# A change to a kernel

A Trainium2 kernel in raw Bass. Each change is traced through the code before it is run; then its result is given, and at the end why.

## The inputs

From the reference program:

~~~python
kernel_name = 'mk_decoder_postln_d4_seqx_r8_7c8a6e'
~~~

The reference program's inputs, by name, type and shape:

~~~text
x: float32 [32, 128, 128]
ctx_512: float32 [32, 77, 64]
L0_attn_Wq: float32 [128, 128]
L0_attn_Wk: float32 [128, 128]
L0_attn_Wv: float32 [128, 128]
L0_attn_Wo: float32 [128, 128]
L0_xattn_Wq: float32 [128, 128]
L0_xattn_bq: float32 [128]
L0_xattn_Wk: float32 [64, 128]
L0_xattn_bk: float32 [128]
L0_xattn_Wv: float32 [64, 128]
L0_xattn_bv: float32 [128]
L0_ffn_Wfc_s: float32 [128, 512]
L0_ffn_bfc_s: float32 [512]
L0_ffn_Wproj_s: float32 [512, 128]
L0_ffn_bproj_s: float32 [128]
L0_ffn_Wr: float32 [128, 8]
L0_ffn_Wfc: float32 [8, 128, 512]
L0_ffn_bfc: float32 [8, 512]
L0_ffn_Wproj: float32 [8, 512, 128]
L0_ffn_bproj: float32 [8, 128]
L1_attn_Wq: float32 [4, 128, 128]
L1_attn_Wk: float32 [4, 128, 128]
L1_attn_Wv: float32 [4, 128, 128]
L1_attn_Wo: float32 [4, 128, 128]
L1_attn_bo: float32 [4, 128]
L1_attn_ln1_g: float32 [4, 128]
L1_attn_ln1_b: float32 [4, 128]
L1_attn_W1: float32 [4, 128, 512]
L1_attn_b1: float32 [4, 512]
L1_attn_W2: float32 [4, 512, 128]
L1_attn_b2: float32 [4, 128]
L1_attn_ln2_g: float32 [4, 128]
L1_attn_ln2_b: float32 [4, 128]
L1_xattn_Wq: float32 [128, 128]
L1_xattn_Wkv: float32 [256, 64]
L1_xattn_Wo: float32 [128, 128]
L1_ffn_gate_w: float32 [8, 128]
L1_ffn_gate_b: float32 [8]
L1_ffn_w0: float32 [8, 256, 128]
L1_ffn_b0: float32 [8, 256]
L1_ffn_w1: float32 [8, 256, 128]
L1_ffn_b1: float32 [8, 256]
L1_ffn_w2: float32 [8, 128, 256]
L1_ffn_b2: float32 [8, 128]
L2_attn_Wq: float32 [128, 128]
L2_attn_bq: float32 [128]
L2_attn_Wk: float32 [128, 128]
L2_attn_bk: float32 [128]
L2_attn_Wv: float32 [128, 128]
L2_attn_bv: float32 [128]
L2_attn_Wo: float32 [128, 128]
L2_attn_bo: float32 [128]
L2_xattn_ln1_g: float32 [128]
L2_xattn_ln1_b: float32 [128]
L2_xattn_ln2_g: float32 [128]
L2_xattn_ln2_b: float32 [128]
L2_xattn_a1_wq: float32 [16, 128, 32]
L2_xattn_a1_wk: float32 [16, 128, 32]
L2_xattn_a1_wv: float32 [16, 128, 32]
L2_xattn_a1_li1_w: float32 [512, 128]
L2_xattn_a1_li1_b: float32 [128]
L2_xattn_a1_lnx_g: float32 [128]
L2_xattn_a1_lnx_b: float32 [128]
L2_xattn_a1_lny_g: float32 [128]
L2_xattn_a1_lny_b: float32 [128]
L2_xattn_a1_ln3_g: float32 [128]
L2_xattn_a1_ln3_b: float32 [128]
L2_xattn_a1_li2_w: float32 [128, 512]
L2_xattn_a1_li2_b: float32 [512]
L2_xattn_a1_li3_w: float32 [512, 128]
L2_xattn_a1_li3_b: float32 [128]
L2_xattn_a2_wq: float32 [16, 128, 32]
L2_xattn_a2_wk: float32 [16, 64, 32]
L2_xattn_a2_wv: float32 [16, 64, 32]
L2_xattn_a2_li1_w: float32 [512, 128]
L2_xattn_a2_li1_b: float32 [128]
L2_xattn_a2_lnx_g: float32 [128]
L2_xattn_a2_lnx_b: float32 [128]
L2_xattn_a2_lny_g: float32 [64]
L2_xattn_a2_lny_b: float32 [64]
L2_xattn_a2_ln3_g: float32 [128]
L2_xattn_a2_ln3_b: float32 [128]
L2_xattn_a2_li2_w: float32 [128, 512]
L2_xattn_a2_li2_b: float32 [512]
L2_xattn_a2_li3_w: float32 [512, 128]
L2_xattn_a2_li3_b: float32 [128]
L2_ffn_weight: float32 [128, 128]
L3_attn_W_q: float32 [128, 128]
L3_attn_b_q: float32 [128]
L3_attn_W_k: float32 [128, 128]
L3_attn_b_k: float32 [128]
L3_attn_W_v: float32 [128, 128]
L3_attn_b_v: float32 [128]
L3_attn_W_o: float32 [128, 128]
L3_attn_b_o: float32 [128]
L3_attn_rel_k_table: float32 [5, 8]
L3_attn_rel_v_table: float32 [5, 8]
L3_xattn_Wq: float32 [128, 128]
L3_xattn_bq: float32 [128]
L3_xattn_Wk: float32 [64, 128]
L3_xattn_bk: float32 [128]
L3_xattn_Wv: float32 [64, 128]
L3_xattn_bv: float32 [128]
L3_ffn_Wq: float32 [128, 128]
L3_ffn_Wk: float32 [128, 128]
L3_ffn_Wv: float32 [128, 128]
L3_ffn_Wo: float32 [128, 128]
L3_ffn_bo: float32 [128]
L3_ffn_Wr: float32 [128, 8]
L3_ffn_We1: float32 [8, 128, 512]
L3_ffn_be1: float32 [8, 512]
L3_ffn_We2: float32 [8, 512, 128]
L3_ffn_be2: float32 [8, 128]
L3_ffn_ln1_g: float32 [128]
L3_ffn_ln1_b: float32 [128]
L3_ffn_ln2_g: float32 [128]
L3_ffn_ln2_b: float32 [128]
~~~

## The kernel

This version passes the check below. Parts that the changes do not touch are left out, as marked.

~~~python
from contextlib import ExitStack
import concourse.bass as bass
from concourse import mybir
F32 = mybir.dt.float32
BF16 = mybir.dt.bfloat16
ALU = mybir.AluOpType
ACT = mybir.ActivationFunctionType
AX_X = mybir.AxisListType.X
P = 128
BATCH = 32
CTX_LEN, CTX_DIM = 77, 64
CHAINS = 2
PER = 4
GROUP = CHAINS * PER
TOK = PER * P
# ... lines 16 to 22 left out
def small_entries():
    out = []
    for n in ("Wq", "Wqs", "Wk", "Wks", "Wv", "Wo"):
        out.append(("L0_attn_" + n, 128))
# ... lines 27 to 30 left out
    for i in range(DEPTH):
        out += [(f"L1_{i}_{n}", 1) for n in ("bo", "ln1_g", "ln1_b", "ln2_g", "ln2_b", "b2")]
        out.append((f"L1_{i}_b1", 4))
    out += [("L1_xattn_Wq", 128), ("L1_xattn_Wk", 128), ("L1_xattn_Wv", 128), ("L1_xattn_Wo", 128)]
# ... lines 35 to 40 left out
    for a in ("L2_a1_", "L2_a2_"):
        out += [(a + n, 1) for n in ("lnx_g", "lnx_b", "lny_g", "lny_b", "ln3_g", "ln3_b", "li1_b", "li3_b")]
        out.append((a + "li2_b", 4))
    out.append(("L2_ffn_W", 128))
    out += [("L3_rel_k", 3), ("L3_rel_v", 3)]
    out += [("L3_ffn_W" + n, 128) for n in "qkvo"]
    out += [("L3_ffn_bo", 1), ("L3_ffn_Wr", EXPERTS), ("L3_ffn_b1", 4 * EXPERTS), ("L3_ffn_b2", EXPERTS),
# ... lines 48 to 52 left out
def pieces():
    out = []
    def piece(name, user, entries, label, key, tail=()):
        out.append(dict(name=name, user=user, entries=entries, freed=(label, key, tail)))
# ... lines 57 to 70 left out
    return out
def columns(entries):
    at, out = 0, {}
    for name, n in entries:
        out[name] = (at, n)
        at += n
    return out, at
# ... lines 78 to 84 stand in the diff
                        rope=False, rel=False, kv=None, kv_after=None, bias=False, bo=None, post=False,
                        linear=False, wipes=False, wiped=None) | k)
        return ("residual", name)
    def xattn(name, after):
        seq.append(dict(kind="xattn", name=name, src="x", after=after))
        return ("residual", name)
    def mlp(name, src, after, res, dst, adds, **k):
        seq.append(dict(kind="mlp", name=name, src=src, after=after, res=res, dst=dst, adds=adds) | k)
        return ("residual", name)
    def moe(name, src, after, **k):
        seq.append(dict(kind="moe", name=name, src=src, after=after) | k)
        return ("residual", name)
# ... lines 97 to 109 stand in the diff
        e = mlp(n + "_mlp", "hn", e, "y", "u" if last else "y", ["x"] if last else [],
# ... lines 111 to 122 stand in the diff
    e = mlp("L2_a1_mlp", "hn", e, "z", "y", ["y"], W1="L2_a1_li2", b1="L2_a1_li2_b", W2="L2_a1_li3", b2="L2_a1_li3_b")
    e = norm("L2_ln2", "y", e, "y", g="L2_ln2")
    e = norm("L2_a2_lnx", "y", e, "hn", g="L2_a2_lnx")
    c = norm("L2_a2_lny", "ctx", ("ctx_loaded", ""), "yc", g="L2_a2_lny", rows=CTX_DIM, cols=CTOK,
             behind="L2_a2_lnx")
    e = mha("L2_a2", "hn", e, "y", "z", D=32, nk=CTX_LEN, kv="yc", kv_after=c, bo="L2_a2_li1_b", wipes=True)
    e = norm("L2_a2_ln3", "z", e, "hn", g="L2_a2_ln3")
    e = mlp("L2_a2_mlp", "hn", e, "z", "u", ["y", "x"], W1="L2_a2_li2", b1="L2_a2_li2_b", W2="L2_a2_li3",
# ... lines 131 to 144 stand in the diff
    return seq, e
SEQ, LAST = sequence()
STOP_AFTER = None
def segments(seq):
    out, norms, prev = [], [], None
    for st in seq:
        if st["kind"] == "norm":
            norms.append(st)
            continue
        out.append(dict(norms=norms, stage=st, prev=prev))
        st["hooks"] = (0, 0, 0, 0) if st.get("D") == 32 else (0, 0, 1)
        norms, prev = [], st
    out.append(dict(norms=norms, stage=None, prev=prev))
# ... lines 158 to 163 left out
def close(seg):
    return seg["prev"] and seg["prev"]["kind"] in ("xattn", "linear")
def crossing(seg, first, second):
# ... lines 167 to 170 left out
    else:
# ... lines 172 to 175 left out
        if seg["stage"] and seg["stage"]["kind"] == "mha":
# ... lines 177 to 179 left out
class Events:
    def __init__(self, nc, ctx, known):
        self.known, self.counts, self.seen = known, {}, {}
        labels = sorted({label for label, _ in known})
        self.sems = {label: ctx.enter_context(nc.semaphore(label)) for label in labels}
        self.make = lambda label: ctx.enter_context(nc.semaphore(label))
# ... lines 186 to 194 left out
    def have(self, label, key):
        assert not self.known or (label, key) in self.known, (label, key)
        return self.sem(label), self.known.get((label, key), 1)
class Banks:
    def __init__(self, psum, rings):
        self.psum, self.rings, self.n, self.tenant, self.place = psum, rings, {}, {}, {}
    def take(self, ring, tile, freed_by):
        i = self.rings[ring][self.n.get(ring, 0) % len(self.rings[ring])]
        self.n[ring] = self.n.get(ring, 0) + 1
        before = self.tenant.get(i)
        self.tenant[i] = freed_by
        self.place[tile] = self.psum[i]
        return self.psum[i], before
    def where(self, tile):
        return self.place[tile]
def decoder(nc, io, known):
# ... lines 211 to 213 left out
    for i, p in enumerate(stream):
# ... lines 215 to 219 left out
    seq, end = SEQ, LAST
    if STOP_AFTER is not None:
        seq = SEQ[:[st["name"] for st in SEQ].index(STOP_AFTER) + 1]
# ... lines 223 to 226 left out
    with ExitStack() as ctx:
        def sb(name, shape, dt=F32):
            return ctx.enter_context(nc.sbuf_tensor(name, shape, dt))
        psum = [ctx.enter_context(nc.psum_tensor(f"bank{i}", [P, 512], F32)) for i in range(8)]
        banks = Banks(psum, {"flow": range(8), "scores": (0, 1, 2, 3), "turned": (4, 5), "attend": (6,), "wide": (7,),
# ... lines 232 to 234 left out
        def W(name, rows=P):
            if name in small_at:
                o, n = small_at[name]
                return small[0:rows, o:o + n]
            slot, o, n = big_at[name]
            return slots[slot][0:rows, o:o + n]
        ident = sb("ident", [P, P])
        identb = sb("identb", [P, P], BF16)
        center = sb("center", [P, P])
        average = sb("average", [P, P])
        center64 = sb("center64", [CTX_DIM, CTX_DIM])
        average64 = sb("average64", [CTX_DIM, CTX_DIM])
        mask = {k: sb("mask_" + k, [P, P], BF16) for k in ("causal", "far")}
        after_mask = sb("after_mask", [P, P])
        eps = {1e-5: sb("eps5", [P, 1]), 1e-6: sb("eps6", [P, 1])}
        tern = sb("tern", [P, P])
        tern_neg = sb("tern_neg", [P, P])
# ... lines 252 to 257 stand in the diff
            B[n] = [sb(f"{n}{c}", [P, TOK]) for c in C]
        B["ctx"] = [sb(f"ctx{c}", [CTX_DIM, CTOK]) for c in C]
        B["yc"] = [B["z"][c][0:CTX_DIM, 0:CTOK] for c in C]
        B["rs"] = part = B["part"]
        gb = B["sq"]
        B["o"] = B["q"]
        silu = [(B["hn"][c], B["hn2"][c]) for c in C]
# ... lines 265 to 294 left out
        gtmp = [sb(f"gtmp{c}", [P, 8, PER, EXPERTS]) for c in C]
        gcol = [sb(f"gcol{c}", [P, 8, PER]) for c in C]
        px = [part[c][:, 0:CTOK].rearrange("p (s k) -> p s k", s=PER) for c in C]
        pxT = [km[c][:, :, 0, :] for c in C]
        vx = [qd[c][:, 0:TOK].rearrange("p (s f) -> p s f", s=PER) for c in C]
        xcol = [sb(f"xcol{c}", [P, 3, PER]) for c in C]
        w_small = ctx.enter_context(nc.semaphore("w_small"))
# ... lines 302 to 307 stand in the diff
            def _(sp):
                sp.dma_start(small[:], io["w_small"]).then_inc(w_small, 16)
            @block.gpsimd
            def _(pool):
                n = 0
                for t, value in [(ident, 0.0), (identb, 0.0), (after_mask, 1.0)] + [(m, 0.0) for m in mask.values()]:
                    nc.gpsimd.memset(t[:], value).then_inc(cleared, 1)
# ... lines 315 to 330 left out
                for i in range(2):
                    nc.gpsimd.memset(rowmax[i][:], 0.0)
            @block.vector
            def _(dve):
                step = [0]
                def link(ins):
                    step[0] += 1
# ... lines 338 to 343 stand in the diff
                dve.wait_ge(shaped, 1)
                nc.vector.tensor_scalar(center[:], ident[:], -1.0 / P, None, ALU.add)
                link(nc.vector.tensor_scalar(center64[:], ident[0:CTX_DIM, 0:CTX_DIM], -1.0 / CTX_DIM, None, ALU.add))
                dve.wait_ge(w_small, 16)
                w = W("L2_ffn_W")
                nc.vector.tensor_copy(gpick[:], W("gate_pick").unsqueeze(2).to_broadcast([P, EXPERTS, P]))
                link(nc.vector.tensor_reduce(tcol[:, 0:1], w, AX_X, ALU.add, apply_absolute_value=True))
                nc.vector.tensor_scalar(rel_col[:, 0:3], W("L3_rel_k"), W("L3_attn_bk"), None, ALU.add)
# ... lines 352 to 358 stand in the diff
                link(nc.vector.tensor_scalar(tcol[:, 2:3], tcol[:, 1:2], 0.5, None, ALU.mult))
# ... lines 360 to 371 stand in the diff
        ev = Events(nc, ctx, known)
        made, have = ev.made, ev.have
        def input_of(after, c):
            label, name = after
            return have(label + (str(c) if label.endswith("_loaded") else ""), (name, c))
        def cols(ap, s):
            return ap[:, s * P:(s + 1) * P]
# ... lines 379 to 382 left out
        def masked_keys(st, c, j):
            rows, nk = 64 if st["D"] == 16 else P, st["nk"]
            keys = B["k"][c][0:rows, 0:PER * nk].rearrange("p (s t) -> p s t", s=PER)
            return km[c][0:rows, :, j, 0:nk], keys, W("mask16" if st["D"] == 16 else "mask8", rows)[:, j:j + 1]
        def output_step(c):
            return min((c + 1) * PER + 2, GROUP + 1)
        segs = segments(seq)
        def norm_rings(seg, c, i):
            if c == 0 and i == 0:
                return ("scores", "scores") if seg["prev"]["kind"] == "mha" else ("flow", "flow")
            if seg["stage"] and seg["stage"]["kind"] == "mha":
# ... lines 394 to 401 left out
        def weight(st, n):
            return W(f"{st['name']}_W{n}", CTX_DIM if st["kv"] and n in "kv" else P)
        with nc.Fori(0, BATCH // GROUP) as g:
            with nc.Block() as block:
                @block.tensor
                def _(pe):
                    def arrived(piece):
                        pe.wait_ge(*have(f"weights{slot_of[piece]}", piece))
                    def bank(tile, freed_by, kind="flow"):
                        b, before = banks.take(kind, tile, freed_by)
                        if before is not None:
                            pe.wait_ge(*have(*before))
                        return b
                    idle = [0]
                    def warm(n, ring="flow"):
                        idle[0] += 1
                        b = bank(("warm", idle[0]), None, ring)
                        for _ in range(n):
                            nc.tensor.matmul(b[:], identb[:], mask["causal"][:].unsqueeze(1).to_broadcast([P, 4, P]),
# ... lines 421 to 426 stand in the diff
                                         B[st["src"]][c][0:rows, 0:w],
                                         start=True, stop=True).then_inc(*made("centred", (n, c)))
                    def variance(st, c, ring):
                        n, rows, w = st["name"], st.get("rows", P), st.get("cols", TOK)
                        b = bank(("variance", n, c), ("log_var", (n, c)), ring)
                        pe.wait_ge(*have("squared", (n, c)))
                        nc.tensor.matmul(b[0:rows, 0:w], (average if rows == P else average64)[:],
                                         B["sq"][c][0:rows, 0:w],
                                         start=True, stop=True).then_inc(*made("variance", (n, c)))
                    def rows_of(st, n, c, src, w, rows, nk, width, ring="flow"):
                        b = bank(("v_raw", n, c), ("v", (n, c)), ring)
                        for s in S:
                            out = b[0:nk, s * width:(s + 1) * width]
                            ins = nc.tensor.matmul(out, src[0:rows, s * nk:(s + 1) * nk], w, start=True, stop=True)
                        ins.then_inc(*made("v_raw", (n, c)))
                    def mha_head(st, c):
# ... lines 443 to 446 left out
                        src = B[st["src"]][c]
                        pe.wait_ge(*input_of(st["after"], c))
                        kv, rows = src, P
                        if st["kv"]:
                            kv = B[st["kv"]][c]
                            rows = P if st["kv"] == "hn2" else CTX_DIM
                            pe.wait_ge(*input_of(st["kv_after"], c))
                        if c == 0 and (D == 32 or st["linear"]):
                            arrived(n + "_qkv" if D == 32 else n)
                        if D == 32:
                            for t in range(4):
                                b = bank(("q_raw", n, c, t), ("q", (n, c, t)), ring)
                                nc.tensor.matmul(b[:, 0:TOK], W(n + "_wq")[:, t * P:(t + 1) * P], src[:],
                                                 start=True, stop=True).then_inc(*made("q_raw", (n, c, t)))
                                b = bank(("k_raw", n, c, t), (k_copied(c), (n, c, t)), ring)
                                nc.tensor.matmul(b[:, 0:PER * nk], W(n + "_wk", rows)[:, t * P:(t + 1) * P],
                                                 kv[:], start=True, stop=True).then_inc(*made("k_raw", (n, c, t)))
                                b = bank(("v_raw", n, c, t), ("v", (n, c, t)), "wide" if c else ring)
                                nc.tensor.matmul(b[0:nk, 0:512], kv[0:rows, t * nk:(t + 1) * nk], W(n + "_wv", rows),
# ... lines 466 to 468 left out
                        M = 64 if D == 16 else P
                        for which in ("q", "qs", "k", "ks") if st["rope"] else ("q", "k"):
                            b = bank((which + "_raw", n, c),
                                     ("near_prod", (n, c)) if st["rel"] and which == "k" else (which, (n, c)), ring)
                            rhs, N = (kv, PER * nk) if which[0] == "k" else (src, TOK)
# ... lines 474 to 476 left out
                        rows_of(st, n, c, kv, weight(st, "v"), rows, nk, P, "wide" if c else ring)
                        if st["rel"]:
                            b = bank(("vT_raw", n, c), ("vT", (n, c)), "attend" if c else ring)
                            nc.tensor.matmul(b[:, 0:TOK], weight(st, "v"), src[:],
                                             start=True, stop=True).then_inc(*made("vT_raw", (n, c)))
                        if st["linear"]:
                            b = bank(("lin_raw", n, c), ("lin_shift", (n, c)), "attend" if c else ring)
                            for s in S:
                                ins = nc.tensor.matmul(cols(b, s), cols(src, s), W(n + "_Wlin"), start=True, stop=True)
# ... lines 486 to 499 left out
                    def mha(st, second, then):
                        n, nk, D = st["name"], st["nk"], st["D"]
                        J = per_block(st)
# ... lines 503 to 565 left out
                        def turn_spread(t):
# ... lines 567 to 571 left out
                            M = 64 if D == 16 else P
# ... lines 573 to 606 left out
                        def output(c):
                            if D == 32 and c == 0:
                                arrived(n + "_out")
                            b = bank(("proj", n, c), ("residual", (n, c)), "attend" if c else "turned")
# ... lines 611 to 641 left out
                    def xattn_head(st, c):
                        n = st["name"]
                        pe.wait_ge(*input_of(st["after"], c))
                        pe.wait_ge(*input_of(("ctx_loaded", ""), c))
# ... lines 646 to 649 left out
                        nc.tensor.matmul(b[:, 0:CTOK], W(n + "_Wk", CTX_DIM), B["ctx"][c][:], start=True,
                                         stop=True).then_inc(*made("k_raw", (n, c)))
                        rows_of(st, n, c, B["ctx"][c], W(n + "_Wv", CTX_DIM), CTX_DIM, CTX_LEN, P)
                        yield
                    def xattn(st, second, then):
# ... lines 655 to 674 left out
                        for c in C:
                            b = bank(("xout", n, c), ("residual", (n, c)))
# ... lines 677 to 682 left out
                    def mlp(st, second, then):
                        n = st["name"]
                        def up(c, m):
                            b = bank(("hid_raw", n, c, m), ("hid", (n, c, m)))
                            nc.tensor.matmul(b[:, 0:TOK], W(st["W1"])[:, m * P:(m + 1) * P], B[st["src"]][c][:],
                                             start=True, stop=True).then_inc(*made("hid_raw", (n, c, m)))
                        pe.wait_ge(*input_of(st["after"], 0))
# ... lines 690 to 695 left out
                        pe.wait_ge(*input_of(st["after"], 1))
                        for m in range(4):
                            up(1, m)
                        for c in C:
                            b = bank(("proj", n, c), ("acc_taken" if st["adds"] else "residual", (n, c)))
# ... lines 701 to 708 left out
                    def moe_head(st, c):
                        n, base = st["name"], "L3_ffn" if st["name"] == "L3_ffn_moe" else st["name"]
                        pe.wait_ge(*input_of(st["after"], c))
                        b = bank(("logits", n, c), ("logits_in", (n, c)))
                        for s in S:
                            out = b[:, s * EXPERTS:(s + 1) * EXPERTS]
                            ins = nc.tensor.matmul(out, cols(B[st["src"]][c], s), W(base + "_Wr"), start=True,
# ... lines 716 to 718 left out
                    def moe(st, second, then):
                        n, base = st["name"], "L3_ffn" if st["name"] == "L3_ffn_moe" else st["name"]
                        work_items = [(e, c) for e in range(EXPERTS + st["shared"]) for c in C]
                        def up(e, c):
                            src = B[st["src"]][c][:]
                            if c == 0:
                                arrived(f"{n}_{e}")
                            if st["glu"]:
                                for m in range(2):
                                    for w, lab, by in (("w1", "gate_raw", "silu"), ("w0", "hid_raw", "gated")):
                                        b = bank((lab, n, e, c, m), (by, (n, e, c, m)))
                                        nc.tensor.matmul(b[:, 0:TOK], W(f"{base}_{w}_{e}")[:, m * P:(m + 1) * P], src,
# ... lines 731 to 734 left out
                            for m in range(4):
                                b = bank(("hid_raw", n, e, c, m), ("hid", (n, e, c, m)))
                                nc.tensor.matmul(b[:, 0:TOK], W(f"{base}_W1_{e}")[:, m * P:(m + 1) * P], src,
# ... lines 738 to 747 left out
                        def down(e, c):
# ... lines 749 to 755 left out
                            M = 2 if st["glu"] else 4
# ... lines 757 to 780 left out
                    def linear(st, second, then):
                        for c in C:
                            if c:
                                drain(second)
                            pe.wait_ge(*input_of(st["after"], c))
                            b = bank(("proj", st["name"], c), ("residual", (st["name"], c)))
                            nc.tensor.matmul(b[:, 0:TOK], tern[:], B["x"][c][:], start=True,
                                             stop=True).then_inc(*made("proj", (st["name"], c)))
                    heads = dict(mha=mha_head, xattn=xattn_head, moe=moe_head)
                    def front(seg, c):
                        for i, st in enumerate(seg["norms"]):
# ... lines 792 to 799 left out
                        if seg["stage"] and seg["stage"]["kind"] in heads:
                            yield from heads[seg["stage"]["kind"]](seg["stage"], c)
                    bodies = dict(mha=mha, xattn=xattn, mlp=mlp, moe=moe, linear=linear)
                    warm(20)
                    first = front(segs[0], 0)
                    for seg, after in zip(segs, segs[1:] + [None]):
                        second = front(seg, 1)
                        crossing(seg, first, second)
                        if after is None:
                            drain(second)
                            break
                        first = front(after, 0)
                        bodies[seg["stage"]["kind"]](seg["stage"], second, first)
                @block.scalar
                def _(act):
                    def tables(name):
                        nc.scalar.preload_act_table_set(name)
                    common = "natural_log_exp_and_others"
                    special = {ACT.Gelu: "gelu_and_others", ACT.Gelu_apprx_tanh: "gelu_apprx_tanh_and_others",
# ... lines 819 to 826 stand in the diff
                        rs = B["rs"][c][0:rows, 0:w]
                        if st["behind"]:
                            act.wait_ge(*have("normed", (st["behind"], c)))
                        act.wait_ge(*have("variance", (n, c)))
                        nc.scalar.activation(rs, banks.where(("variance", n, c))[0:rows, 0:w], ACT.Ln,
                                             bias=eps[st["eps"]][0:rows]).then_inc(*made("log_var", (n, c)))
                        act.wait_ge(*have("log_var", (n, c)))
                        nc.scalar.activation(rs, rs, ACT.Exp, scale=-0.5).then_inc(*made("rstd", (n, c)))
                    def mha_head(st, c):
                        n, nk, D = st["name"], st["nk"], st["D"]
                        J = per_block(st)
# ... lines 838 to 854 left out
                        M = 64 if D == 16 else P
# ... lines 856 to 859 left out
                        for j in range(J):
                            src = raw[:, :, 0:M].rearrange("p s (r j d) -> p s r j d", j=J, d=D)[:, :, :, j, :]
                            dst = (vm16 if D == 16 else vm)[c][0:nk, :, j, :] \
                                .rearrange("p s (r j d) -> p s r j d", j=J, d=D)[:, :, :, j, :]
                            ins = nc.scalar.activation(dst, src, ACT.Copy)
# ... lines 865 to 873 left out
                    def mha(st, second, then):
                        n, nk, D = st["name"], st["nk"], st["D"]
                        J = per_block(st)
# ... lines 877 to 1010 left out
                    heads = dict(mha=mha_head, xattn=xattn_head, moe=moe_head)
                    def front(seg, c):
# ... lines 1013 to 1020 left out
                        if seg["stage"] and seg["stage"]["kind"] in heads:
                            yield from heads[seg["stage"]["kind"]](seg["stage"], c)
                    bodies = dict(mha=mha, xattn=xattn, mlp=mlp, moe=moe, linear=linear)
                    tables(common)
                    first = front(segs[0], 0)
                    for seg, after in zip(segs, segs[1:] + [None]):
                        second = front(seg, 1)
                        crossing(seg, first, second)
                        if after is None:
                            drain(second)
                            break
                        first = front(after, 0)
                        bodies[seg["stage"]["kind"]](seg["stage"], second, first)
                @block.vector
                def _(dve):
                    linked = [0]
                    def link(ins):
                        linked[0] += 1
                        ins.then_inc(*made("vector_step", linked[0]))
                        dve.wait_ge(*have("vector_step", linked[0]))
# ... lines 1041 to 1047 stand in the diff
                        if st["g"] is None:
                            V.tensor_tensor(dst, cen, rs, ALU.mult).then_inc(*made("normed", (n, c)))
                            return
                        gain, shift = W(st["g"] + "_g", rows), W(st["g"] + "_b", rows)
                        if "dst2" in st:
                            dst2 = B[st["dst2"]][c][0:rows, 0:w]
                            link(V.tensor_tensor(rs, cen, rs, ALU.mult))
                            V.tensor_scalar(dst2, rs, W(st["g2"] + "_g", rows), W(st["g2"] + "_b", rows), ALU.mult, ALU.add)
                            V.tensor_scalar(dst, rs, gain, shift, ALU.mult, ALU.add).then_inc(*made("normed", (n, c)))
                            return
                        link(V.scalar_tensor_tensor(dst, cen, gain, rs, ALU.mult, ALU.mult))
                        if st["add"]:
                            V.scalar_tensor_tensor(dst, dst, shift, B[st["add"]][c][:], ALU.add,
                                                   ALU.add).then_inc(*made("normed", (n, c)))
                        else:
                            V.tensor_scalar(dst, dst, shift, None, ALU.add).then_inc(*made("normed", (n, c)))
                    def mha_head(st, c):
                        n, nk, D = st["name"], st["nk"], st["D"]
                        J = per_block(st)
                        M = 64 if D == 16 else P
                        scale = float(D) ** -0.5
                        if D == 32:
                            for t in range(4):
                                dve.wait_ge(*have("q_raw", (n, c, t)))
                                V.tensor_scalar(q4[c][:, t, :], banks.where(("q_raw", n, c, t))[:, 0:TOK], scale, None,
                                                ALU.mult).then_inc(*made("q", (n, c, t)))
# ... lines 1074 to 1079 left out
                        if st["rope"]:
                            for a in "qk":
# ... lines 1082 to 1087 left out
                                link(V.tensor_tensor(out, raw[0], wide[0], ALU.mult))
                                dve.wait_ge(*have(a + "s_raw", (n, c)))
                                V.tensor_tensor(other, raw[1], wide[1], ALU.mult).then_inc(*made(a + "s", (n, c)))
# ... lines 1091 to 1093 left out
                        else:
                            for a in "qk":
# ... lines 1096 to 1099 left out
                                if a == "q" and st["bias"]:
                                    V.tensor_scalar(out, raw, W(f"{n}_bq"), scale, ALU.add, ALU.mult).then_inc(*made(a, (n, c)))
                                elif a == "q":
                                    V.tensor_scalar(out, raw, scale, None, ALU.mult).then_inc(*made(a, (n, c)))
# ... lines 1104 to 1112 left out
                        for j in range(1, J, 2):
                            out, keys, sel = masked_keys(st, c, j)
                            V.tensor_scalar(out, keys, sel, None, ALU.mult).then_inc(*made("k_masked_v", (n, c, j)))
                        if st["rel"]:
# ... lines 1117 to 1119 left out
                            link(V.scalar_tensor_tensor(near[c][:, :, 2 * P:3 * P], raw, rel_col[:, 2:3], qv, ALU.add, ALU.mult))
                            V.tensor_copy(near[c][:, :, 3 * P:3 * P + 1], near[c][:, :, 2 * P:2 * P + 1])
                            V.scalar_tensor_tensor(near[c][:, :, 3 * P + 1:4 * P], raw[:, :, 0:P - 1], rel_col[:, 1:2],
                                                   qv[:, :, 1:P], ALU.add, ALU.mult).then_inc(*made("near_prod", (n, c)))
# ... lines 1124 to 1126 left out
                            V.tensor_scalar(B["hn"][c][:], raw, rel_col[:, 4:5], None, ALU.add)
# ... lines 1128 to 1132 left out
                        if st["linear"]:
# ... lines 1134 to 1136 left out
                            link(V.tensor_reduce(top, raw[:, :, 0:64].rearrange("p s (h d) -> p s h d", h=4), AX_X, ALU.max))
                            V.tensor_scalar(ke[c][:], raw[:, :, 64:P], 0.0, None, ALU.min)
                            V.tensor_scalar(kx[c][:], raw[:, :, 64:P], 0.0, None, ALU.max)
                            for s in S:
                                ins = V.tensor_tensor(qe[c][:, s, :].rearrange("p (h d) -> p h d", h=4),
                                                      raw[:, s, 0:64].rearrange("p (h d) -> p h d", h=4),
                                                      top[:, s, :].unsqueeze(2).to_broadcast([P, 4, 16]), ALU.subtract)
# ... lines 1144 to 1146 left out
                    def mha(st, second, then):
                        n, nk, D = st["name"], st["nk"], st["D"]
                        J = per_block(st)
                        def global_softmax(c):
# ... lines 1151 to 1153 left out
                            link(V.tensor_reduce(total, qe[c][:].rearrange("p s (h d) -> p s h d", h=4), AX_X, ALU.add))
                            link(V.reciprocal(inv, total))
                            for s in S:
                                qv = qe[c][:, s, :].rearrange("p (h d) -> p h d", h=4)
                                V.tensor_tensor(qv, qv, inv[:, s, :].unsqueeze(2).to_broadcast([P, 4, 16]), ALU.mult)
                            V.tensor_tensor(ke[c][:], ke[c][:], kx[c][:], ALU.add).then_inc(*made("lin_ready", (n, c)))
                        def global_heads(c):
# ... lines 1161 to 1167 left out
                            link(V.tensor_tensor(lctx[c][:], raw[:, :, 0:64], den.to_broadcast([64, PER, 64]), ALU.mult))
                            V.tensor_tensor(lctx[c][:], lctx[c][:], W("lin_block", 64).unsqueeze(1)
                                            .to_broadcast([64, PER, 64]), ALU.mult).then_inc(*made("lin_ctx", (n, c)))
                        def row_max(t):
# ... lines 1172 to 1175 left out
                            for r in blocks(st):
                                dve.wait_ge(*have("scores", (n, c, s, r)))
                                V.tensor_reduce(m[:, 4 * r:4 * r + J], banks.where(("scores", n, c, s, r))[:, 0:J * nk]
                                                .rearrange("p (j k) -> p j k", j=J), AX_X, ALU.max,
                                                negate=True).then_inc(*made("row_max", (n, c, s, r)))
                            if st["rel"]:
                                dve.wait_ge(*have("row_max", (n, c, s, blocks(st)[-1])))
                                for i in range(2):
                                    link(V.scalar_tensor_tensor(m[:], diag[c][:, s, i * 16:(i + 1) * 16], -1.0, m[:],
                                                                ALU.mult, ALU.min))
# ... lines 1186 to 1189 left out
                        def invert(t):
# ... lines 1191 to 1213 left out
                            else:
                                for i, a in enumerate([inv[:]] + [nearexp[t % 2][:, i, :] for i in range(per_feature(st) - 1)]):
# ... lines 1216 to 1218 left out
                        def untangle(t):
                            c, s = items[t]
                            for r in blocks(st):
# ... lines 1222 to 1228 left out
                                if st["post"]:
                                    ins = V.tensor_tensor(out, raw, after_mask[:].unsqueeze(1).to_broadcast([P, J, P]), ALU.mult)
# ... lines 1231 to 1233 left out
                        def context(t):
# ... lines 1235 to 1239 left out
                            if st["rel"]:
                                v_own, v_before = cols(B["hn2"][c], s), cols(B["hn"][c], s)
                                t1, t2 = near[c][:, s, 0:P], near[c][:, s, P:2 * P]
                                V.tensor_tensor(t1, by[:, 1, :], v_own, ALU.mult)
# ... lines 1244 to 1257 left out
                        def add_residual(c):
                            b = banks.where(("proj", n, c))[:, 0:TOK]
                            dve.wait_ge(*have("proj", (n, c)))
                            if st["bo"]:
                                bo = out_bias[n][:] if n in out_bias else W(st["bo"])
                                V.scalar_tensor_tensor(B[st["dst"]][c][:], b, bo, B[st["res"]][c][:], ALU.add,
                                                       ALU.add).then_inc(*made("residual", (n, c)))
                            else:
                                V.tensor_tensor(B[st["dst"]][c][:], b, B[st["res"]][c][:], ALU.add
                                                ).then_inc(*made("residual", (n, c)))
# ... lines 1268 to 1297 left out
                    def xattn(st, second, then):
# ... lines 1299 to 1312 left out
                        for c in C:
                            dve.wait_ge(*have("xout", (n, c)))
                            V.scalar_tensor_tensor(B["u"][c][:], banks.where(("xout", n, c))[:, 0:TOK], W(n + "_bv"),
                                                   B["x"][c][:], ALU.add, ALU.add).then_inc(*made("residual", (n, c)))
                    def mlp(st, second, then):
                        n = st["name"]
                        drain(second)
                        for c in C:
                            b = banks.where(("proj", n, c))[:, 0:TOK]
                            dst = B[st["dst"]][c][:]
                            dve.wait_ge(*have("proj", (n, c)))
                            if not st["adds"]:
                                V.scalar_tensor_tensor(dst, b, W(st["b2"]), B[st["res"]][c][:], ALU.add, ALU.add
                                                       ).then_inc(*made("residual", (n, c)))
# ... lines 1327 to 1332 left out
                            V.tensor_tensor(dst, part[c][:], B[st["adds"][0]][c][:], ALU.add).then_inc(*made("residual", (n, c)))
# ... lines 1334 to 1338 left out
                    def moe_head(st, c):
# ... lines 1340 to 1344 left out
                        if st["on"] == "probs":
                            link(V.tensor_reduce(k[6], raw, AX_X, ALU.max))
                            V.tensor_tensor(T[0], raw, bc(k[6]), ALU.subtract).then_inc(*made("logits_in", (n, c)))
# ... lines 1348 to 1355 left out
                    def moe(st, second, then):
                        n, base = st["name"], "L3_ffn" if st["name"] == "L3_ffn_moe" else st["name"]
                        desc = W("descending").unsqueeze(1).to_broadcast(wide)
                        for c in C:
# ... lines 1360 to 1378 left out
                            V.tensor_tensor(k[6], k[0], k[2], ALU.subtract).then_inc(*made("gate_gap", (n, c)))
# ... lines 1380 to 1397 left out
                        def gated(e, c):
                            for m in range(2):
# ... lines 1400 to 1402 left out
                                V.scalar_tensor_tensor(hid[c][:, m, :], b, W(base + "_b0")[:, 2 * e + m:2 * e + m + 1],
                                                       silu[c][m][:], ALU.add, ALU.mult).then_inc(*made("gated", (n, e, c, m)))
                        def combine(e, c):
                            b = banks.where(("expert", n, e, c))[:, 0:TOK]
                            bias = W(base + "_b2")[:, e:e + 1]
                            u, src = B["u"][c][:], B[st["src"]][c][:]
                            dve.wait_ge(*have("expert", (n, e, c)))
                            if st["shared"] and e == 0:
                                V.scalar_tensor_tensor(u, b, bias, src, ALU.add, ALU.add).then_inc(*made("expert_taken", (n, e, c)))
# ... lines 1412 to 1416 left out
                            if e == E - 1:
                                V.tensor_tensor(u, u, part[c][:], ALU.add).then_inc(*made("residual", (n, c)))
# ... lines 1419 to 1432 left out
                    def linear(st, second, then):
                        for c in C:
# ... lines 1435 to 1437 left out
                            V.tensor_tensor(B["u"][c][:], banks.where(("proj", st["name"], c))[:, 0:TOK], B["x"][c][:], ALU.add
                                            ).then_inc(*made("residual", (st["name"], c)))
# ... lines 1440 to 1559 left out
    for a, src in (("L2_a1_", "L2_xattn_a1_"), ("L2_a2_", "L2_xattn_a2_")):
# ... lines 1561 to 1576 left out
def shape_constants():
    import numpy as np
    D = P // HEADS
# ... lines 1580 to 1616 left out
~~~

## The check

Each version is built for the chip and then run in the instruction-level simulator with its race detector on. The run must end, and the outputs must be finite and agree with the reference within bounds. A version can fail by a data race, a semaphore race, a deadlock, NaN or inf, wrong values, a read of memory that it has not written, or a refusal by the build. The simulator fills memory that was never written with NaN and refuses most reads of bytes that still belong to an earlier tile.

## Change 1, to the kernel above

~~~diff
--- before.py
+++ after.py
@@ -78,7 +78,8 @@
 def sequence():
     seq = []
     def norm(name, src, after, dst, **k):
-        seq.append(dict(kind="norm", name=name, src=src, after=after, dst=dst, eps=1e-5, g=None, add=None, behind=None) | k)
+        seq.append(dict(kind="norm", name=name, src=src, after=after, dst=dst, eps=1e-5, g=None, add=None, behind=None,
+                        centred=False) | k)
         return ("normed", name)
     def mha(name, src, after, res, dst, **k):
         seq.append(dict(kind="mha", name=name, src=src, after=after, res=res, dst=dst, D=8, nk=P, mask=None,
@@ -97,13 +98,13 @@
     e = mha("L0_attn", "x", ("x_loaded", ""), "x", "u", mask="causal", rope=True)
     e = norm("L0_attn_ln", "u", e, "x")
     e = xattn("L0_xattn", e)
-    e = norm("L0_xattn_ln", "u", e, "x")
+    e = norm("L0_xattn_ln", "u", e, "x", centred=True)
     e = moe("L0_ffn", "x", e, shared=True, act=ACT.Gelu_apprx_tanh, glu=False, on="logits")
     e = norm("L0_ffn_ln", "u", e, "x")
     for i in range(DEPTH):
         n = f"L1_{i}"
         y = "x" if i == 0 else "y"
-        e = norm(n + "_ln1", y, e, "hn", g=n + "_ln1")
+        e = norm(n + "_ln1", y, e, "hn", g=n + "_ln1", centred=i == 0)
         e = mha(n, "hn", e, y, "y", D=16, mask="causal", linear=True, bo=n + "_bo")
         e = norm(n + "_ln2", "y", e, "hn", g=n + "_ln2")
         last = i == DEPTH - 1
@@ -111,12 +112,12 @@
                 W1=n + "_W1", b1=n + "_b1", W2=n + "_W2", b2=n + "_b2")
     e = norm("L1_attn_ln", "u", e, "x")
     e = mha("L1_xattn", "x", e, "x", "u", nk=CTX_LEN, kv="ctx", kv_after=("ctx_loaded", ""))
-    e = norm("L1_xattn_ln", "u", e, "x")
+    e = norm("L1_xattn_ln", "u", e, "x", centred=True)
     e = moe("L1_ffn", "x", e, shared=False, act=ACT.Silu, glu=True, on="logits")
     e = norm("L1_ffn_ln", "u", e, "x")
     e = mha("L2_attn", "x", e, "x", "u", mask="causal", bias=True, bo="L2_attn_bo")
-    e = norm("L2_attn_ln", "u", e, "x")
-    e = norm("L2_ln1", "x", e, "y", g="L2_ln1")
+    e = norm("L2_attn_ln", "u", e, "x", centred=True)
+    e = norm("L2_ln1", "x", e, "y", g="L2_ln1", centred=True)
     e = norm("L2_a1_lnx", "y", e, "hn", g="L2_a1_lnx", g2="L2_a1_lny", dst2="hn2")
     e = mha("L2_a1", "hn", e, "y", "z", D=32, kv="hn2", kv_after=e, post=True, bo="L2_a1_li1_b")
     e = norm("L2_a1_ln3", "z", e, "hn", g="L2_a1_ln3")
@@ -131,14 +132,14 @@
             b2="L2_a2_li3_b")
     e = norm("L2_xattn_ln", "u", e, "x")
     seq.append(dict(kind="linear", name="L2_ffn", src="x", after=e))
-    e = norm("L2_ffn_ln", "u", ("residual", "L2_ffn"), "x")
+    e = norm("L2_ffn_ln", "u", ("residual", "L2_ffn"), "x", centred=True)
     e = mha("L3_attn", "x", e, "x", "u", mask="far", rel=True, bias=True, bo="L3_attn_bo",
             wiped="L2_a2")
-    e = norm("L3_attn_ln", "u", e, "x")
+    e = norm("L3_attn_ln", "u", e, "x", centred=True)
     e = xattn("L3_xattn", e)
-    e = norm("L3_xattn_ln", "u", e, "x")
+    e = norm("L3_xattn_ln", "u", e, "x", centred=True)
     e = mha("L3_ffn", "x", e, "x", "u", bo="L3_ffn_bo")
-    e = norm("L3_ffn_ln1", "u", e, "y", g="L3_ffn_ln1", eps=1e-6)
+    e = norm("L3_ffn_ln1", "u", e, "y", g="L3_ffn_ln1", eps=1e-6, centred=True)
     e = moe("L3_ffn_moe", "y", e, shared=False, act=ACT.Gelu, glu=False, on="probs")
     e = norm("L3_ffn_ln2", "u", e, "u", g="L3_ffn_ln2", eps=1e-6, add="x")
     e = norm("L3_ffn_ln", "u", e, "x")
@@ -252,6 +253,9 @@
         tcol = sb("tcol", [P, 4])
         rel_col = sb("rel_col", [P, 6])
         const_v = sb("const_v", [P, 2])
+        centred_weights = ["L0_xattn_Wv", "L1_xattn_Wo", "L2_attn_Wo", "L3_attn_Wo", "L3_xattn_Wv", "L3_ffn_Wo"]
+        centred_biases = ["L2_attn_bo", "L3_attn_bo", "L0_xattn_bv", "L3_xattn_bv", "L3_ffn_bo"]
+        wmean = sb("wmean", [P, len(centred_weights) + 1])
         out_bias = {n: sb("out_bias_" + n, [P, 1]) for n in ("L2_attn", "L3_attn")}
         B = {}
         for n in ("x", "u", "y", "z", "hn", "hn2", "sq", "part", "q", "k", "oL1"):
@@ -302,6 +306,7 @@
         cleared = ctx.enter_context(nc.semaphore("cleared"))
         shaped = ctx.enter_context(nc.semaphore("shaped"))
         setup_step = ctx.enter_context(nc.semaphore("setup_step"))
+        weights_centred = ctx.enter_context(nc.semaphore("weights_centred"))
         setup_sum = ctx.enter_context(nc.semaphore("setup_sum"))
         with nc.Block() as block:
             @block.sync
@@ -338,6 +343,7 @@
                     ins.then_inc(setup_step, 1)
                     dve.wait_ge(setup_step, step[0])
                 nc.vector.memset(average[:], 1.0 / P)
+                nc.vector.memset(wmean[:], 0.0)
                 nc.vector.memset(average64[:], 1.0 / CTX_DIM)
                 for value, t in eps.items():
                     link(nc.vector.memset(t[:], value))
@@ -352,7 +358,20 @@
                 nc.vector.tensor_scalar(rel_col[:, 3:6], W("L3_rel_v"), W("L3_rel_v")[:, 0:1], None, ALU.subtract)
                 nc.vector.tensor_copy(const_v[:, 0:1], W("L2_attn_bv"))
                 link(nc.vector.tensor_tensor(const_v[:, 1:2], W("L3_rel_v")[:, 0:1], W("L3_attn_bv"), ALU.add))
+                for i, name in enumerate(centred_weights):
+                    rows = CTX_DIM if name.endswith("Wv") else P
+                    ins = nc.vector.tensor_reduce(wmean[0:rows, i:i + 1], W(name, rows), AX_X, ALU.add)
+                link(ins)
+                link(nc.vector.tensor_scalar(wmean[:, 0:len(centred_weights)], wmean[:, 0:len(centred_weights)], 1.0 / P,
+                                             None, ALU.mult))
+                for i, name in enumerate(centred_weights):
+                    rows = CTX_DIM if name.endswith("Wv") else P
+                    ins = nc.vector.tensor_scalar(W(name, rows), W(name, rows), wmean[0:rows, i:i + 1], None, ALU.subtract)
+                ins.then_inc(weights_centred, 1)
                 dve.wait_ge(setup_sum, 2)
+                for i, name in enumerate(centred_biases):
+                    ins = nc.vector.tensor_copy(W(name), psum[2][:, i:i + 1])
+                link(ins)
                 for i, n in enumerate(out_bias):
                     nc.vector.tensor_tensor(out_bias[n][:], psum[1][:, i:i + 1], W(n + "_bo"), ALU.add)
                 link(nc.vector.tensor_scalar(tcol[:, 1:2], psum[0][:, 0:1], 1.0 / P, 1e-5, ALU.mult, ALU.max))
@@ -360,12 +379,18 @@
                 link(nc.vector.tensor_scalar(tcol[:, 3:4], tcol[:, 1:2], -0.5, None, ALU.mult))
                 link(nc.vector.tensor_scalar(tern[:], w, tcol[:, 2:3], tcol[:, 1:2], ALU.is_gt, ALU.mult))
                 link(nc.vector.tensor_scalar(tern_neg[:], w, tcol[:, 3:4], tcol[:, 1:2], ALU.is_lt, ALU.mult))
-                nc.vector.tensor_tensor(tern[:], tern[:], tern_neg[:], ALU.subtract)
+                link(nc.vector.tensor_tensor(tern[:], tern[:], tern_neg[:], ALU.subtract))
+                link(nc.vector.tensor_reduce(tcol[:, 0:1], tern[:], AX_X, ALU.add))
+                link(nc.vector.tensor_scalar(tcol[:, 1:2], tcol[:, 0:1], 1.0 / P, None, ALU.mult))
+                nc.vector.tensor_scalar(tern[:], tern[:], tcol[:, 1:2], None, ALU.subtract)
             @block.tensor
             def _(pe):
                 pe.wait_ge(setup_step, 4)
                 nc.tensor.matmul(psum[0][:, 0:1], average[:], tcol[:, 0:1], start=True, stop=True).then_inc(setup_sum, 1)
                 pe.wait_ge(setup_step, 5)
+                pe.wait_ge(weights_centred, 1)
+                for i, name in enumerate(centred_biases):
+                    nc.tensor.matmul(psum[2][:, i:i + 1], center[:], W(name), start=True, stop=True)
                 for i, n in enumerate(out_bias):
                     ins = nc.tensor.matmul(psum[1][:, i:i + 1], W(n + "_Wo"), const_v[:, i:i + 1], start=True, stop=True)
                 ins.then_inc(setup_sum, 1)
@@ -421,6 +446,8 @@
                                              start=True, stop=True)
                     def centre(st, c, ring):
                         n, rows, w = st["name"], st.get("rows", P), st.get("cols", TOK)
+                        if st["centred"]:
+                            return
                         pe.wait_ge(*input_of(st["after"], c))
                         b = bank(("centred", n, c), ("normed", (n, c)), ring)
                         nc.tensor.matmul(b[0:rows, 0:w], (center if rows == P else center64)[:],
@@ -819,8 +846,9 @@
                                ACT.Silu: "silu_and_others"}
                     def square(st, c):
                         n, rows, w = st["name"], st.get("rows", P), st.get("cols", TOK)
-                        act.wait_ge(*have("centred", (n, c)))
-                        nc.scalar.activation(B["sq"][c][0:rows, 0:w], banks.where(("centred", n, c))[0:rows, 0:w],
+                        act.wait_ge(*(input_of(st["after"], c) if st["centred"] else have("centred", (n, c))))
+                        src = B[st["src"]][c] if st["centred"] else banks.where(("centred", n, c))
+                        nc.scalar.activation(B["sq"][c][0:rows, 0:w], src[0:rows, 0:w],
                                              ACT.Square).then_inc(*made("squared", (n, c)))
                     def inverse_deviation(st, c):
                         n, rows, w = st["name"], st.get("rows", P), st.get("cols", TOK)
@@ -1041,7 +1069,7 @@
                     V = nc.vector
                     def apply(st, c):
                         n, rows, w = st["name"], st.get("rows", P), st.get("cols", TOK)
-                        cen = banks.where(("centred", n, c))[0:rows, 0:w]
+                        cen = (B[st["src"]][c] if st["centred"] else banks.where(("centred", n, c)))[0:rows, 0:w]
                         rs = B["rs"][c][0:rows, 0:w]
                         dst = B[st["dst"]][c][0:rows, 0:w]
                         dve.wait_ge(*have("rstd", (n, c)))
~~~

### Trace

1. The diff, hunk by hunk.
 - `norm` gains the key `centred`, default False.
 - It becomes True for L0_xattn_ln, L1_0_ln1, L1_xattn_ln, L2_attn_ln, L2_ln1, L2_ffn_ln, L3_attn_ln, L3_xattn_ln and L3_ffn_ln1.
 - Two name lists and `wmean` [P, 7] F32 (28 bytes per partition) are added, with semaphore `weights_centred`.
 - Vector setup adds: a memset of `wmean`, six row reductions, a scale, six in-place subtractions in `small`, five copies from `psum[2]`, and a row-mean subtraction on `tern`.
 - Tensor setup adds a wait and five N=1 matmuls into `psum[2]`.
 - `centre` returns early when centred; `square` and `apply` then read `B[st["src"]]`.

2. Setup semaphore counts. Do the constants 4 and 5 in the Tensor block still name the same events? Links are: two `eps` memsets (1, 2), `center64` (3), the reduction into `tcol[:, 0:1]` (4), `const_v` (5). The new wmean memset is unlinked, and the new links start at 6. So `pe.wait_ge(setup_step, 4)` and `5` keep their meaning. Vector alone increments the semaphore, and each link waits for its own count.

3. Setup cycle. Vector increments `weights_centred` before `dve.wait_ge(setup_sum, 2)`. Tensor gives its first `setup_sum` after step 4, then waits for 5 and `weights_centred`, then gives the second. Neither side needs something behind the other's wait. The order closes.

4. `wmean` contents. Columns 0 and 4 (the two Wv) get rows 0:64 only, yet the scale reads `wmean[:, 0:6]` on all 128 rows. Is that a read of unwritten bytes? `nc.vector.memset(wmean[:], 0.0)` covers all seven columns and precedes linked instructions on the same engine. The reductions are followed by `link(ins)`. The scale is linked before the subtractions use it as a pointer scalar. The Trainium skill, on VectorE, warns that a same-engine read-after-write needs a semaphore; these links supply it.

5. In-place weight writes. The six `tensor_scalar` writes touch disjoint columns of `small`, and the last increments `weights_centred`. Vector is strict FIFO, so the last completion covers the others. Tensor reads `W(n + "_Wo")` for `out_bias` only after that wait, so it sees the centred Wo. The small load is one DMA waited at 16 before the first use, outside the Fori, so no later trip restores the old weights. Main-block readers come after the setup Block.

6. Biases. `matmul(psum[2][:, i:i+1], center[:], W(name), start=True, stop=True)` for i = 0..4. `center` is I - 1/P, written before link 3. Each start clears written bits over the bank but not data, and nothing accumulates, so columns 0..4 all survive. The final increment is on the last `out_bias` matmul; matmuls complete in program order, so `setup_sum` 2 covers psum[2]. The copies take one PSUM input each, and no Tensor instruction is then active on banks 1 or 2. `link(ins)` follows the copies, before `out_bias` reads `W(n + "_bo")`. This is sound.

7. Do the named weights lie in `small`? L1_xattn_Wo and L3_ffn_Wo are printed there, and L2_attn_Wo and L3_attn_Wo were already used by setup. The xattn entries are left out. `xattn_head` reads `W(n + "_Wk", CTX_DIM)` and `_Wv` with only input waits in its printed lines and no `arrived`, which points to residency. The bv names are used by the xattn residual.

8. `tern`. `link(tensor_tensor(tern, tern, tern_neg))` now waits before the reduction into `tcol[:, 0:1]`. The old value there was read by the psum[0] matmul, finished before `setup_sum` 2. `tcol[:, 1:2]` is overwritten after both ternary instructions that read it were linked. The final subtract is followed by the Block end. The operand `w` is not altered.

9. Algebra: which axis must be zero-mean? Features are on partitions, and out[m] = sum over k of lhsT[k, m] * rhs[k]. Mean over m vanishes when each lhsT row sums to zero along the free axis, which is what AX_X and a per-row subtraction give. The bias setup uses `W(n + "_Wo")` as lhsT. `linear` uses `tern[:]` as lhsT. `rows_of` uses W as rhs, giving v[token, feature] with the mean over free features zero.

10. xattn has no Wo. Would several heads break zero-mean by weighting feature groups differently? `px` is `part[c][:, 0:CTOK]` seen as "p (s k)", one probability row per query and sequence with no head axis. The same weights multiply all 128 features, so zero-mean survives. A per-query normalisation is common to all features as well.

11. Residuals, norm by norm.
 - L0_xattn_ln: residual x is L0_attn_ln's output, g None, zero-mean.
 - L1_0_ln1: x straight from L0_ffn_ln.
 - L1_xattn_ln: x from L1_attn_ln, no bo, Wo centred.
 - L2_attn_ln: x from L1_ffn_ln; `out_bias` is centred Wo^T bv plus centred bo.
 - L2_ln1: x from L2_attn_ln.
 - L2_ffn_ln: x from L2_xattn_ln plus the centred tern product.
 - L3_attn_ln: x from L2_ffn_ln; the relative-value constant passes through centred Wo in `const_v`.
 - L3_xattn_ln: x from L3_attn_ln; Wv and bv centred.
 - L3_ffn_ln1: x from L3_xattn_ln; Wo and bo centred.
 None rests on a norm with gain. Removing a common mean also leaves each following norm unchanged.

12. `square` now waits `input_of(st["after"], c)`. It reads what Vector wrote under `residual` or `normed` for that c. For L2_ln1 the wait is on `normed` of L2_attn_ln. The wait was already implied through Tensor's centring, so no new dependency can form a cycle here.

13. WAR on `sq`. Formerly ACT also waited on a Tensor matmul. Could a previous variance matmul still read `sq[c]`? For L2_ln1, variance -> log_var -> rstd -> normed(L2_attn_ln) -> square. For the residual cases, the same chain ran before the stage, and proj (`xout` in the xattn stages) is a later Tensor matmul completed before residual. Tensor and Vector users of `gb` before that point are covered too.

14. `apply` reads src. RAW from Vector's own residual: `have("rstd")` follows square, which waited for residual. WAR: `u` is rewritten only by a later Vector residual or combine, and ACT's square read ended before `normed`. L2_ln1 overwrites part via ACT Ln only after variance, after normed of the previous norm. The two SBUF inputs start on partition 0.

15. Banks. Skipping these takes shifts the flow and scores rings. Does a new tenant clash? Every `take` returns its previous tenant and `bank` waits for it, and `where` is called for "centred" only in the uncentred branch. Removing a bank held until `normed` loosens the ring. A shifted slot could meet a longer-held tenant; the hook bodies that would settle this are partly left out, so it remains a small risk. No printed waiter needs the dropped `centred` event.

16. Weighing. The riskiest new access is ACT's direct read of `B[src]`, closed by `act.wait_ge(*(input_of(...)))`, with its later overwrite closed by squared -> variance -> rstd -> normed. The numerical argument holds for all nine norms. Remaining doubt lies in the shifted bank sequence and in unprinted code. The forecast is a pass.

Verdict before the run: it passes the check (chance of passing: 85 in 100).

### Result

The version passed the check. It also gave the right result on a Trainium2 chip.

## Why change 1 passed

A near version read memory that it had not written, or went out of bounds:

~~~text
RuntimeError: Attempt to read data for sbuf tensor wmean (id: 27) accessed memory that's partially uninitialized
~~~

From that version to this one:

~~~diff
--- before.py
+++ after.py
@@ -344,4 +344,5 @@
                     dve.wait_ge(setup_step, step[0])
                 nc.vector.memset(average[:], 1.0 / P)
+                nc.vector.memset(wmean[:], 0.0)
                 nc.vector.memset(average64[:], 1.0 / CTX_DIM)
                 for value, t in eps.items():
~~~

The easiest place to break is `wmean`. Its columns 0 and 4 belong to `L0_xattn_Wv` and `L3_xattn_Wv`, whose reductions use `rows = CTX_DIM`, so they write rows 0 to 63 only. The next instruction scales `wmean[:, 0:len(centred_weights)]`, that is columns 0 to 5 on all 128 rows. Rows 64 to 127 of those two columns have one writer before that scale, `nc.vector.memset(wmean[:], 0.0)`.

The near version differs only by lacking that line. Its message, "sbuf tensor wmean ... partially uninitialized", fits the full-height scale: the later subtractions read `wmean[0:rows, i:i + 1]`, rows that were written. The deciding rule comes from the check and the message: a Vector read such as this scale's must not touch unwritten bytes, even when the result for those rows is unused.

The rest holds by order and algebra. `link(ins)` stands between reductions and scale, and the scale is linked before the subtractions. `weights_centred` precedes the Tensor reads of the changed weights. A zero row sum of each `lhsT`, or a zero mean over the features of Wv and of each bias, keeps the residual's mean at zero, so skipping `center` is sound. `square` now waits on `input_of(st["after"], c)` before reading `B[st["src"]]`.

The trace in hindsight. The forecast was right. Step 4 decided it: it named columns 0 and 4, rows 0:64 and the memset that covers the rest; the near run confirms it.

Step 14 is false in "`u` is rewritten only by a later Vector residual or combine": the norm `L3_ffn_ln2` has dst "u", so `apply` rewrites it too, also on Vector and after its own `rstd`.

Step 15 is false in "Every `take` returns its previous tenant and `bank` waits for it": `bank` waits only `if before is not None`, and `warm` passes None; those tenants are Tensor writes.

Steps 7, 10, 13 and 15 rested partly on left-out lines. The pass settles the doubts over resident weights and the shifted banks for this build; the chip result was also right.

To carry over. When per-row statistics of operands with different heights share one tile and a later instruction reads the tile at full height, check that the rows which the shorter operands leave out were written first.
